# A change to a kernel

A Trainium2 kernel in raw Bass. Each change is traced through the code before it is run; then its result is given, and at the end why.

## The inputs

From the reference program:

~~~python
kernel_name = 'mk_xattn_ffn_d1_seqx_r4_3cb367'
~~~

The reference program's inputs, by name, type and shape:

~~~text
x: float32 [4, 1024, 256]
ctx_768: float32 [4, 77, 192]
mask_BxS2_bf1: bool [4, 77]
L0_xattn_Wq: float32 [256, 256]
L0_xattn_Wk: float32 [192, 256]
L0_xattn_Wv: float32 [192, 256]
L0_xattn_Wo: float32 [256, 256]
L0_ffn_shared_up: float32 [1024, 256]
L0_ffn_shared_gate: float32 [1024, 256]
L0_ffn_shared_down: float32 [256, 1024]
L0_ffn_routed_up: float32 [7, 1024, 256]
L0_ffn_routed_gate: float32 [7, 1024, 256]
L0_ffn_routed_down: float32 [7, 256, 1024]
L0_ffn_router_w: float32 [7, 256]
~~~

## The kernel

This version passes the check below. Parts that the changes do not touch are left out, as marked.

~~~python
import concourse.bass as bass
from concourse import mybir
from contextlib import ExitStack
F32 = mybir.dt.float32
F32R = mybir.dt.float32r
I32 = mybir.dt.int32
U8 = mybir.dt.uint8
BF16 = mybir.dt.bfloat16
ACT = mybir.ActivationFunctionType
ALU = mybir.AluOpType
AX = mybir.AxisListType
P = 128
B, N, D = 4, 1024, 256
M, DC = 77, 192
H, HD = 16, 16
F, E = 1024, 7
TOK = B * N
TILES = TOK // P
TPB_LOG = 3
KT = D // P
HH = H // 2
SC = HH * M
CH = -(-SC // P)
SP_ = CH * P
VW = HD + 1
FIRST_HEAD = [c * P // M for c in range(CH)]
HEADS_IN = [min(HH - 1, (c * P + P - 1) // M) - c * P // M + 1 for c in range(CH)]
HMAX = max(HEADS_IN)
BLK = 256
NBLK = TOK // BLK
FT = F // P
WCOLS = 3 * KT * F
EPS_LN = 1e-5
EPS_TOP = 1e-9
UNROLL = 4
LX = 3
PIECE = WCOLS // TILES
WCH = 1024
NW = WCOLS // WCH
CONST_LOADS, CTX_LOADS = 9, 8
def cut(o, n):
    return slice(o, o + n)
def bc(ap, axis, n):
    a = ap.unsqueeze(axis)
    return a.to_broadcast([n if k == axis else s for k, s in enumerate(a.shape)])
def program(nc, x, ctx_t, mask, mask_t, wq, wk, wv, wo, router, experts, ident, head_sel, val_sel, upper,
            expert_no, token_no, pads, out):
    xn2_d = nc.dram_tensor("xn2_d", (TOK + P, D), F32, kind="Internal").ap()
    x1_d = nc.dram_tensor("x1_d", (TOK, D), F32, kind="Internal").ap()
    val_d = nc.dram_tensor("val_d", (B, H * M, VW), F32, kind="Internal").ap()
    table_d = nc.dram_tensor("table_d", (E * TOK, 2), I32, kind="Internal").ap()
    with ExitStack() as stack:
        def sb(name, shape, dt=F32):
            return stack.enter_context(nc.sbuf_tensor(name, shape, dt))
        def sem(name):
            return stack.enter_context(nc.semaphore(name))
        def sems(name, n):
            return [sem(f"{name}{k}") for k in range(n)]
# ... lines 59 to 65 left out
        taken = {"A": 0, "B": 0}
        def part(phase, *shape):
            n = 1
            for k in shape:
                n *= k
            o = taken[phase]
            taken[phase] = o + n
            assert taken[phase] <= 5 * FT * P
            ap = arena[:, cut(o, n)]
            if len(shape) == 2:
                ap = ap.rearrange("p (a b) -> p a b", a=shape[0])
            return ap
# ... lines 78 to 96 left out
        attT = sb("attT", [P, KT, P])
# ... lines 98 to 100 left out
        logits = sb("logits", [P, TILES, E])
# ... lines 102 to 104 left out
        ones_b = sb("ones_b", [P, P], BF16)
        masks_b = sb("masks_b", [P, TILES, E], BF16)
        before_b = sb("before_b", [P, TILES, E], BF16)
        total_b = sb("total_b", [P, E], BF16)
        expert_s = sb("expert_s", [P, 2, E])
        token_s = sb("token_s", [P, TILES + 1], I32)
        pay = sb("pay", [P, 2, TILES, 2], I32)
# ... lines 112 to 114 left out
        def route_part(k):
            return keys_f[:, cut(k * TILES * E, TILES * E)].rearrange("p (t e) -> p t e", e=E)
        def route_col(k):
            return keys_f[:, cut(6 * TILES * E + k * TILES, TILES)]
        r_prob, r_sel, r_one, r_two, r_sum, r_pos = (route_part(k) for k in range(6))
        r_a, r_p1, r_p2, r_b, r_w = (route_col(k) for k in range(5))
# ... lines 121 to 129 left out
        ps = stack.enter_context(nc.psum_tensor("ps", [P, 8, 512], F32))
        S0, T0, T1, M1, M2 = 0, 4, 5, 6, 7
        XT_BANK, GATE, UP, Y_BANK, RANK = 0, 1, 3, 5, 7
# ... lines 133 to 153 left out
        pe_xt, pe_qp, pe_ot, pe_wo, pe_x2t, pe_r = (sem(n) for n in ("pe_xt", "pe_qp", "pe_ot", "pe_wo", "pe_x2t", "pe_r"))
        pe_s, pe_eta, pe_etb, pe_pv = (sems(n, 2) for n in ("pe_s", "pe_eta", "pe_etb", "pe_pv"))
        ac_xnt, ac_qt, ac_ont, ac_x2t = (sem(n) for n in ("ac_xnt", "ac_qt", "ac_ont", "ac_x2t"))
# ... lines 157 to 159 left out
        dv_shifted, ac_route, dv_masks, pe_rank, dv_pos, dv_counts, st_table = (sem(n) for n in ("dv_shifted", "ac_route", "dv_masks", "pe_rank", "dv_pos", "dv_counts", "st_table"))
        b_xin, b_x1, b_out, b_gather, b_slots_g, b_slots_s, b_add = (sem(n) for n in ("b_xin", "b_x1", "b_out", "b_gather", "b_slots_g", "b_slots_s", "b_add"))
        b_t, b_xhi, b_xlo, b_y, b_ysb = (sem(n) for n in ("b_t", "b_xhi", "b_xlo", "b_y", "b_ysb"))
        b_g, b_u, b_silu, b_h, b_hhi, b_hlo = (sems(n, 4) for n in ("b_g", "b_u", "b_silu", "b_h", "b_hhi", "b_hlo"))
        ld_raw, b_whi, b_wlo = sem("ld_raw"), sem("b_whi"), sem("b_wlo")
        waited = {name: sem(f"{name}_waited") for name in ("DVE", "Pool", "SP")}
        block = stack.enter_context(nc.Block())
        def phase_a(eng, step, first, last, with_batch=False):
            batch = lambda f: [f] if with_batch else []
            lo, hi = UNROLL, TILES - UNROLL
            for i in range(first, lo):
                step(i % UNROLL, lambda o, i=i: 0 <= i + o < TILES, lambda o, i=i: i + o, *batch(lambda o, i=i: (i + o) >> TPB_LOG))
            with eng.Fori(lo // UNROLL, hi // UNROLL) as u:
                t = u * UNROLL
                at = {o: eng.snap(t + o, min_val=lo + o, max_val=hi - UNROLL + o)
                      for o in range(-LX - 1, 2 * UNROLL)}
                if with_batch:
                    of_body = eng.snap(u >> 1, min_val=0, max_val=B - 1)
                    before = eng.snap((t - 1) >> TPB_LOG, min_val=0, max_val=B - 1)
                    batches = {-1: before, **{o: of_body for o in range(UNROLL)}}
                for j in range(UNROLL):
                    step(j, lambda o: True, lambda o, j=j: at[j + o], *batch(lambda o, j=j: batches[j + o]))
            for i in range(hi, last + 1):
                step(i % UNROLL, lambda o, i=i: 0 <= i + o < TILES, lambda o, i=i: i + o, *batch(lambda o, i=i: (i + o) >> TPB_LOG))
        def uses(tile, slot, ring):
            return ((tile - slot) >> (ring.bit_length() - 1)) + 1
        def routed(eng, begin, new_expert, finish):
            g = eng.alloc_register(f"{eng.engine.name}_g")
            def next_block(e, b, was, now):
                n = eng.snap(g, min_val=NBLK + 1, max_val=(E + 1) * NBLK - 1)
                begin(e, b, n, was, now)
                eng.reg_add(g, g, 1)
            def blocks(e, par):
                n = eng.value_load(counts[0:1, 0, bass.ds(e, 1)], min_val=1, max_val=NBLK)
                with eng.Fori(0, 5) as q:
                    with eng.If(q * 3 + 1 < n):
                        with eng.Fori(0, 3) as j:
                            b = eng.snap(q * 3 + j + 1, min_val=1, max_val=NBLK - 1)
                            with eng.If(b < n):
                                next_block(e, b, par, par)
                            eng.nop()
                    eng.nop()
            eng.wait_ge(dv_counts, 1)
            begin(0, 0, NBLK, 0, 1)
            eng.reg_mov(g, NBLK + 1)
            if new_expert:
                new_expert(0, 1, None)
            blocks(0, 1)
            with eng.Fori(0, (E - 1) // 2) as v:
                v = eng.snap(v, min_val=0, max_val=(E - 1) // 2 - 1)
                for k in range(2):
                    e = eng.snap(v * 2 + (1 + k), min_val=1 + k, max_val=E - 2 + k)
                    next_block(e, 0, 1 - k, k)
                    if new_expert:
                        new_expert(e, k, v)
                    blocks(e, k)
            finish(eng.snap(g, min_val=NBLK + E, max_val=(E + 1) * NBLK))
        def apart(eng):
            eng.sem_inc(waited[eng.engine.name], 1)
        def rows(ap, r, n=2):
            return ap[bass.ds(r, n * P), :].rearrange("(t p) d -> p t d", p=P)
        @block.sync
        def _(sp):
# ... lines 223 to 266 left out
            sp.wait_ge(po_wlo, TILES)
            sp.dma_start(raw[:], experts[1]).then_inc(ld_raw, 16)
            sp.wait_ge(b_t, 1)
            sp.dma_start(xin[:], rows(xn2_d, BLK)).then_inc(b_xin, 16)
# ... lines 271 to 278 left out
            sp.dma_start(rows(out, (NBLK - 2) * BLK), y[:]).then_inc(b_out, 16)
            sp.dma_start(x1b[:], rows(x1_d, (NBLK - 1) * BLK)).then_inc(b_x1, 16)
            last_row = sp.alloc_register("sp_last_row")
            def begin(e, b, g, was, now):
                if isinstance(g, int):
                    sp.wait_ge(st_table, 16 * 2 * TILES)
                    sp.dma_start(slots_g[:], rows(table_d, 0)).then_inc(b_slots_g, 16)
                    sp.wait_ge(b_ysb, NBLK)
                    sp.dma_start(rows(out, (NBLK - 1) * BLK), y[:]).then_inc(b_out, 16)
                    sp.reg_mov(last_row, 0)
                    return
                row = sp.snap(e * TOK + b * BLK, min_val=BLK, max_val=E * TOK - BLK)
                sp.wait_ge(b_gather, (g - NBLK) * 32)
                sp.dma_start(slots_g[:], rows(table_d, row)).then_inc(b_slots_g, 16)
                end(g)
                sp.reg_mov(last_row, row)
            def end(g):
                before = sp.snap(last_row, min_val=0, max_val=E * TOK - BLK)
                sp.wait_ge(b_add, (g - NBLK) * 32)
                sp.dma_start(slots_s[:], rows(table_d, before)).then_inc(b_slots_s, 16)
            def finish(g):
                end(g)
                sp.wait_ge(b_out, 16 * NBLK)
                sp.wait_ge(b_add, (g - NBLK) * 32 + 32)
                apart(sp)
            routed(sp, begin, None, finish)
        @block.gpsimd
        def _(po):
            def deviation(mv, s_eps, s_pow, s_dev, n):
                po.tensor_scalar(mv[:, 1:2], mv[:, 1:2], EPS_LN, None, ALU.add).then_inc(s_eps, 1)
                po.wait_ge(s_eps, n)
                po.tensor_tensor(mv[:, 1:2], mv[:, 1:2], power[:], ALU.pow).then_inc(s_pow, 1)
                po.wait_ge(s_pow, n)
                apart(po)
                po.tensor_scalar(mv[:, 2:3], mv[:, 0:1], mv[:, 1:2], -1.0, ALU.mult, ALU.mult).then_inc(s_dev, 1)
# ... lines 314 to 316 left out
            def step(s, has, tile):
# ... lines 318 to 325 left out
                if has(-2):
# ... lines 327 to 331 left out
                    po.tensor_tensor(w_lo[0][:, bass.ds(o, PIECE)], raw[:, bass.ds(o, PIECE)],
                                     w_hi[0][:, bass.ds(o, PIECE)].bitcast(F32), ALU.subtract).then_inc(po_wlo, 1)
            phase_a(po, step, -2, TILES + 1)
            po.wait_ge(dv_pos, 1)
            po.wait_ge(ld_pads, 16)
            for t in range(TILES):
                for k in range(2):
                    po.indirect_dma_start(out=table_d, out_offset=bass.IndirectOffsetOnAxis(ap=pos[:, k, t:t + 1], axis=0),
                                          in_=pay[:, k, t, :], in_offset=None).then_inc(st_table, 16)
            def begin(e, b, g, was, now):
                r = g - NBLK
                po.wait_ge(b_slots_g, r * 16 + 16)
                po.wait_ge(b_t, g)
                apart(po)
                for t in range(2):
                    po.indirect_dma_start(out=xin[:, t, :], out_offset=None, in_=xn2_d,
                                          in_offset=bass.IndirectOffsetOnAxis(ap=slots_g[:, t, 0:1], axis=0)).then_inc(b_gather, 16)
                if not isinstance(g, int):
                    add(g)
            def add(g):
                r = g - NBLK
                po.wait_ge(b_ysb, g)
                for t in range(2):
                    po.wait_ge(b_add, r * 32 + 16 * t)
                    apart(po)
                    po.indirect_dma_start(out=out, out_offset=bass.IndirectOffsetOnAxis(ap=slots_s[:, t, 0:1], axis=0),
                                          in_=y[:, t, :], in_offset=None, compute_op=ALU.add).then_inc(b_add, 16)
            def first_expert(e, par, v):
                if v is None:
                    po.wait_ge(b_out, 16 * NBLK)
                    po.wait_ge(st_zero, 32)
                    for t in range(2):
                        if t:
                            po.wait_ge(b_add, 16)
                        po.indirect_dma_start(out=out, out_offset=bass.IndirectOffsetOnAxis(ap=token_s[:, TILES:TILES + 1], axis=0),
                                              in_=zero[:], in_offset=None, compute_op=ALU.add).then_inc(b_add, 16)
            routed(po, begin, first_expert, add)
        @block.tensor
        def _(pe):
# ... lines 371 to 384 left out
            def transpose_probs(half):
                for c in range(CH):
                    bank, col = (T0, c * P) if c < 3 else (T1, (c - 3) * P)
                    i = nc.tensor.transpose(ps[:, bank, cut(col, P)], prob[:, half, cut(c * P, P)], ident_s[:])
                    if c == 2:
                        i.then_inc(pe_eta[half], 1)
                i.then_inc(pe_etb[half], 1)
            def attend(half, batch):
                for c in range(CH):
                    n = HEADS_IN[c] * VW
                    i = mm(ps[:, M2, cut((half * HH + FIRST_HEAD[c]) * VW, n)], probT[:, half, cut(c * P, P)],
                           vals[:, batch, half, cut(c * HMAX * VW, n)] if isinstance(batch, int) else
                           vals[:, bass.ds(batch, 1), half, cut(c * HMAX * VW, n)],
                           start=half == 0 and c == 0, stop=half == 1 and c == CH - 1, skip_group_check=True)
                i.then_inc(pe_pv[half], 1)
            def score(half, batch):
                for q in range(2):
                    n = SC // 2
                    i = mm(ps[:, S0 + 2 * half + q, 0:n], qT[:, half, :],
                           keys[:, batch, half, cut(q * n, n)] if isinstance(batch, int) else
                           keys[:, bass.ds(batch, 1), half, cut(q * n, n)], start=True, stop=True)
                i.then_inc(pe_s[half], 1)
            def transpose_rows(dst, src):
                for k in range(KT):
                    i = nc.tensor.transpose(dst[:, cut(k * P, P)], src[:, cut(k * P, P)], ident_s[:])
                return i
# ... lines 411 to 479 left out
            def transpose_block(g, wait):
                wait()
                if not (isinstance(g, int) and g == 0):
                    pe.wait_ge(b_xlo, g)
                for k in range(KT):
                    for t in range(2):
                        i = nc.tensor.transpose(ps[:, XT_BANK, cut(k * BLK + t * P, P)], xin[:, t, cut(k * P, P)], ident_s[:])
                i.then_inc(b_t, 1)
            def down(g, par):
                if not (isinstance(g, int) and g == 1):
                    pe.wait_ge(b_ysb, g - 1)
                for p in range(4):
                    pe.wait_ge(b_hhi[p], g)
                    pe.wait_ge(b_hlo[p], g)
                    for t in range(2):
                        for f in (2 * p, 2 * p + 1):
                            o = 2 * KT * F + f * D
                            for n, (a, w) in enumerate(((hid_hi, w_hi), (hid_lo, w_hi), (hid_hi, w_lo))):
                                i = mm(ps[:, Y_BANK + t, 0:D], a[:, f, cut(t * P, P)], w[par][:, cut(o, D)],
                                       start=f == 0 and n == 0, stop=f == FT - 1 and n == 2)
                i.then_inc(b_y, 1)
            def gate_up(g, par):
                pe.wait_ge(b_xlo, g + 1)
                for p in range(4):
                    if p >= 2:
                        pe.wait_ge(b_h[p - 2], g + 1)
                    for m, (bank, ready) in enumerate(((GATE + p % 2, b_g[p]), (UP + p % 2, b_u[p]))):
                        for f in range(2):
                            for k in range(KT):
                                o = (m * KT + k) * F + (2 * p + f) * P
                                for n, (w, a) in enumerate(((w_hi, xT_hi), (w_hi, xT_lo), (w_lo, xT_hi))):
                                    i = mm(ps[:, bank, cut(f * BLK, BLK)], w[par][:, cut(o, P)], a[:, k, :],
                                           start=k == 0 and n == 0, stop=k == KT - 1 and n == 2)
                        i.then_inc(ready, 1)
            def shared(g):
                transpose_block(g, lambda: pe.wait_ge(b_xin, g * 16 + 16))
                if not (isinstance(g, int) and g == 0):
                    down(g, 0)
                gate_up(g, 0)
            pe.wait_ge(po_wlo, TILES)
            shared(0)
            shared(1)
            pe.wait_ge(dv_masks, 1)
            mm(ps[:, RANK, 0:TILES * E], upper_s[:], masks_b[:].rearrange("p t e -> p (t e)"), start=True, stop=False)
            mm(ps[:, RANK, 0:TILES * E], ones_b[:], before_b[:].rearrange("p t e -> p (t e)"), start=False, stop=True)
            mm(ps[:, RANK, cut(TILES * E, E)], ones_b[:], total_b[:], start=True, stop=True).then_inc(pe_rank, 1)
            with pe.Fori(2, NBLK) as g:
                shared(pe.snap(g, min_val=2, max_val=NBLK - 1))
            def begin(e, b, g, was, now):
                transpose_block(g, lambda: pe.wait_ge(b_gather, (g - NBLK) * 32 + 32))
                down(g, was)
                if isinstance(b, int):
                    pe.wait_ge(b_wlo, (e + 1) * NW)
                gate_up(g, now)
            routed(pe, begin, None, lambda g: down(g, 1))
        @block.scalar
        def _(ac):
            for dst, src in ((ctx_s[:, 0, :], ctx_t[0:P, :]), (ctx_s[0:DC - P, 1, :], ctx_t[P:DC, :]),
# ... lines 538 to 540 left out
                             (mask_k[0:M, :], mask_t)):
                ac.dma_start(dst, src).then_inc(ld_ctx, 16)
            def copy(dst, src):
                return nc.scalar.activation(dst, src, ACT.Copy)
            def soften(half, n):
                ac.wait_ge(dv_sub[half], n)
                nc.scalar.activation(prob[:, half, 0:SC], prob[:, half, 0:SC], ACT.Exp, scale=HD ** -0.5).then_inc(ac_exp[half], 1)
            def probs_a(half, n):
                ac.wait_ge(pe_eta[half], n)
                copy(probT[:, half, 0:3 * P], ps[:, T0, 0:3 * P]).then_inc(ac_eta[half], 1)
            def normalise(dst, src, mv):
                return nc.scalar.activation(dst, src, ACT.Identity, bias=mv[:, 2:3], scale=mv[:, 1:2])
            def step(s, has, tile):
                if has(-1):
                    probs_a(1, tile(-1) + 1)
                if has(-LX):
                    ac.wait_ge(pe_x2t, tile(-LX) + 1)
                    copy(xn2T[:].rearrange("p k n -> p (k n)"), ps[:, M1, 0:D]).then_inc(ac_x2t, 1)
                if has(1):
                    ac.wait_ge(pe_xt, tile(1) + 1)
                    copy(xnT[:].rearrange("p k n -> p (k n)"), ps[:, M1, 0:D]).then_inc(ac_xnt, 1)
                if has(0):
                    soften(0, tile(0) + 1)
                if has(1):
                    ac.wait_ge(pe_qp, tile(1) + 1)
                    copy(qT[:].rearrange("p k n -> p (k n)"), ps[:, M1, D:2 * D]).then_inc(ac_qt, 1)
                if has(-2):
                    ac.wait_ge(po_dev2, tile(-2) + 1)
                    if has(-4):
                        ac.wait_ge(pe_x2t, tile(-4) + 1)
                        ac.wait_ge(st_xn2[s % 2], uses(tile(-4), s % 2, 2) * 16)
                    normalise(xn2[:, s % 2, :], x1[:, s % 2, :], mv2[:, s % 2, :]).then_inc(ac_xn2, 1)
                if has(-1):
                    ac.wait_ge(pe_ot, tile(-1) + 1)
                    copy(attT[:].rearrange("p k n -> p (k n)"), ps[:, T1, D:2 * D]).then_inc(ac_ont, 1)
                if has(0):
                    soften(1, tile(0) + 1)
                    probs_a(0, tile(0) + 1)
                if has(2):
                    ac.wait_ge(po_dev1, tile(2) + 1)
                    if has(0):
                        ac.wait_ge(pe_xt, tile(0) + 1)
                    normalise(xn[:, s % 2, :], xa[:, (s + 2) % UNROLL, :], mv1[:, s % 2, :]).then_inc(ac_xn, 1)
            phase_a(ac, step, -2, TILES + LX - 1)
            def act_block(g):
                ac.wait_ge(b_t, g + 1)
                copy(xT_hi[:].rearrange("p k n -> p (k n)"), ps[:, XT_BANK, :]).then_inc(b_xhi, 1)
                def high(p):
                    ac.wait_ge(b_h[p], g + 1)
                    copy(hid_hi[:, cut(2 * p, 2), :], hid[:, cut(2 * p, 2), :]).then_inc(b_hhi[p], 1)
                for p in range(4):
                    ac.wait_ge(b_g[p], g + 1)
                    if p >= 2:
                        ac.wait_ge(b_h[p - 2], g + 1)
                    nc.scalar.activation(gate[:, p % 2, :], ps[:, GATE + p % 2, :], ACT.Silu).then_inc(b_silu[p], 1)
                    if p:
                        high(p - 1)
                high(3)
            def high_weights(at, par):
                ac.wait_ge(ld_raw, at * 16)
                for c in range(NW):
                    copy(w_hi[par][:, cut(c * WCH, WCH)], raw[:, cut(c * WCH, WCH)]).then_inc(b_whi, 1)
            def load_raw(at):
                ac.wait_ge(b_wlo, (at - 1) * NW)
                if not isinstance(at, int):
                    at = nc.s_assert_within(at, 0, E, skip_runtime_bounds_check_because="the last body's load is left out")
                ac.dma_start(raw[:], experts[bass.ds(at, 1)].rearrange("a p n -> p (a n)")).then_inc(ld_raw, 16)
            act_block(0)
            high_weights(1, 1)
            load_raw(2)
            ac.wait_ge(dv_shifted, 1)
            nc.scalar.activation(r_prob, r_prob, ACT.Exp).then_inc(ac_route, 1)
            with ac.Fori(1, NBLK) as g:
                act_block(ac.snap(g, min_val=1, max_val=NBLK - 1))
            def new_expert(e, par, v):
                if v is None:
                    high_weights(e + 2, 1 - par)
                    load_raw(e + 3)
                elif par == 0:
                    high_weights(e + 2, 1)
                    with ac.If(v < 2):
                        load_raw(e + 3)
                    ac.nop()
                else:
                    with ac.If(v < 2):
                        high_weights(e + 2, 0)
                        load_raw(e + 3)
                    ac.nop()
            routed(ac, lambda e, b, g, was, now: act_block(g), new_expert, lambda g: None)
        @block.vector
        def _(dv):
            V = nc.vector
            links = [0]
            def link(i):
                links[0] += 1
                i.then_inc(dv_link, 1)
                dv.wait_ge(dv_link, links[0])
# ... lines 638 to 642 left out
            def key_values():
                dv.wait_ge(ld_ctx, 16 * CTX_LOADS)
                V.tensor_copy(keep_k[0:M], mask_k[0:M])
                link(V.tensor_copy(keep, mask_s[:]))
                V.tensor_scalar(drop, keep, -1.0, 1.0, ALU.mult, ALU.add)
                link(V.tensor_reduce(count, keep.rearrange("p (b k) -> p b k", b=B), AX.X, ALU.add))
                V.tensor_scalar(some, count, 1.0, None, ALU.min)
                link(V.tensor_scalar(count, count, 1.0, None, ALU.max))
                V.reciprocal(rcount, count)
                link(V.tensor_scalar(none, some, -1.0, 1.0, ALU.mult, ALU.add))
                link(V.tensor_tensor(keep_v[0:M], keep_k[0:M], none[0:M], ALU.max))
                dv.wait_ge(pe_keys, 1)
                for h in range(KT):
                    link(V.tensor_tensor(keys_m, ps[:, h, 0:B * M], keep, ALU.mult))
                    per_batch = keys_m.rearrange("p (b k) -> p b k", b=B)
                    link(V.tensor_reduce(ksum, per_batch, AX.X, ALU.add))
                    link(V.tensor_tensor(kmean, ksum, rcount, ALU.mult))
                    link(V.tensor_tensor(fill.rearrange("p (b k) -> p b k", b=B), drop.rearrange("p (b k) -> p b k", b=B),
                                         bc(kmean, 2, M), ALU.mult))
                    link(V.tensor_tensor(keys_m, keys_m, fill, ALU.add))
                    for b in range(B):
                        i = V.tensor_tensor(keys[:, b, h, :].rearrange("p (h k) -> p h k", h=HH),
                                            bc(keys_m[:, cut(b * M, M)], 1, HH), bc(head_s[:], 2, M), ALU.mult)
                    link(i)
                V.tensor_copy(scratch[:, 63:64], kmean[:, 0:1]).then_inc(dv_keys, 1)
                dv.wait_ge(pe_vals, 1)
                for b in range(B):
                    by_head = val_x[0:M, b, :].rearrange("k (h c) -> k h c", h=H)
                    V.tensor_scalar(by_head[:, :, 0:HD], ps[0:M, 2 + b, 0:D].rearrange("k (h c) -> k h c", h=H),
                                    keep_v[0:M, b:b + 1], None, ALU.mult)
                    i = V.tensor_copy(by_head[:, :, HD], keep_v[0:M, b:b + 1].to_broadcast([M, H]))
                i.then_inc(dv_valx, 1)
            def chunk_values():
                dv.wait_ge(ld_valc, 16 * B * KT * 2)
                for b in range(B):
                    for h in range(KT):
                        i = V.tensor_tensor(vals[:, b, h, :].rearrange("p (c j w) -> p c j w", c=CH, j=HMAX),
                                            bc(val_c[:, b, h], 2, HMAX), bc(valsel_s[:], 3, VW), ALU.mult)
                i.then_inc(dv_vals, 1)
            def norm_stats(src, stat, mv, s_bn, s_ag, n):
                V.bn_stats(stat, src).then_inc(s_bn, 1)
                dv.wait_ge(s_bn, n)
                apart(dv)
                V.bn_aggr(mv[:, 0:2], stat).then_inc(s_ag, 1)
# ... lines 687 to 694 left out
            def probs_b(half, n):
                dv.wait_ge(pe_etb[half], n)
                V.tensor_copy(probT[:, half, 3 * P:], ps[:, T1, 0:2 * P]).then_inc(dv_etb[half], 1)
            def step(s, has, tile):
# ... lines 699 to 720 left out
                if has(-1):
                    heads = ps[:, M2, 0:H * VW].rearrange("p (h c) -> p h c", h=H)
                    dv.wait_ge(pe_pv[1], tile(-1) + 1)
                    V.reciprocal(rsum[:], heads[:, :, HD]).then_inc(dv_rc, 1)
                    dv.wait_ge(dv_rc, tile(-1) + 1)
                    V.tensor_tensor(att[:].rearrange("p (h c) -> p h c", h=H), heads[:, :, 0:HD],
                                    bc(rsum[:], 2, HD), ALU.mult).then_inc(dv_norm, 1)
                if has(2):
                    n = tile(2) + 1
# ... lines 730 to 738 left out
            key_values()
            chunk_values()
            phase_a(dv, step, 0, TILES + LX)
            def block_of(g, finish):
                dv.wait_ge(b_xhi, g + 1)
                V.tensor_tensor(xT_lo[:].rearrange("p k n -> p (k n)"), ps[:, XT_BANK, :],
                                xT_hi[:].rearrange("p k n -> p (k n)").bitcast(F32), ALU.subtract).then_inc(b_xlo, 1)
                if finish:
                    finish(g)
                def low(p):
                    dv.wait_ge(b_hhi[p], g + 1)
                    pair = cut(2 * p, 2)
                    V.tensor_tensor(hid_lo[:, pair, :], hid[:, pair, :], hid_hi[:, pair, :].bitcast(F32),
                                    ALU.subtract).then_inc(b_hlo[p], 1)
                for p in range(4):
                    dv.wait_ge(b_silu[p], g + 1)
                    dv.wait_ge(b_u[p], g + 1)
                    V.tensor_tensor(hid[:, cut(2 * p, 2), :].rearrange("p f n -> p (f n)"), gate[:, p % 2, :],
                                    ps[:, UP + p % 2, :], ALU.mult).then_inc(b_h[p], 1)
                    if p:
                        low(p - 1)
                low(3)
            def end_shared(g):
                dv.wait_ge(b_y, g)
                dv.wait_ge(b_x1, g * 16)
                if not (isinstance(g, int) and g == 1):
                    dv.wait_ge(b_out, g * 16 - 16)
                V.tensor_tensor(y, ps[:, cut(Y_BANK, 2), 0:D], x1b, ALU.add).then_inc(b_ysb, 1)
            def end_routed(g):
                dv.wait_ge(b_y, g)
                dv.wait_ge(b_slots_s, (g - NBLK) * 16)
                dv.wait_ge(b_add, (g - NBLK) * 32)
                for t in range(2):
                    i = V.tensor_scalar(y[:, t, :], ps[:, Y_BANK + t, 0:D], slots_s[:, t, 1:2].bitcast(F32), None, ALU.mult)
                i.then_inc(b_ysb, 1)
            def low_weights(at, par):
                for c in range(NW):
                    dv.wait_ge(b_whi, (at - 1) * NW + c + 1)
                    V.tensor_tensor(w_lo[par][:, cut(c * WCH, WCH)], raw[:, cut(c * WCH, WCH)],
                                    w_hi[par][:, cut(c * WCH, WCH)].bitcast(F32), ALU.subtract).then_inc(b_wlo, 1)
            def choose():
                rank = bc(expert_s[:, 1, :], 1, TILES)
                link(V.tensor_reduce(r_a, logits[:], AX.X, ALU.max))
                V.tensor_tensor(r_prob, logits[:], bc(r_a, 2, E), ALU.subtract).then_inc(dv_shifted, 1)
                dv.wait_ge(ac_route, 1)
                link(V.tensor_reduce(r_a, r_prob, AX.X, ALU.add))
                link(V.reciprocal(r_b, r_a))
                link(V.tensor_tensor(r_prob, r_prob, bc(r_b, 2, E), ALU.mult))
                for top, one in ((r_p1, r_one), (r_p2, r_two)):
                    link(V.tensor_reduce(top, r_prob, AX.X, ALU.max))
                    link(V.tensor_tensor(r_sel, r_prob, bc(top, 2, E), ALU.is_equal))
                    link(V.tensor_tensor(r_sel, r_sel, rank, ALU.mult))
                    link(V.tensor_reduce(r_a, r_sel, AX.X, ALU.max))
                    link(V.tensor_tensor(one, rank, bc(r_a, 2, E), ALU.is_equal))
                    if one is r_one:
                        link(V.scalar_tensor_tensor(r_prob, one, -2.0, r_prob, ALU.mult, ALU.add))
                link(V.tensor_tensor(r_a, r_p1, r_p2, ALU.add))
                link(V.tensor_scalar(r_a, r_a, EPS_TOP, None, ALU.add))
                link(V.reciprocal(r_b, r_a))
                for k, top in enumerate((r_p1, r_p2)):
                    V.tensor_tensor(pay[:, k, :, 1].bitcast(F32), top, r_b, ALU.mult)
                    V.tensor_copy(pay[:, k, :, 0], token_s[:, 0:TILES])
                link(V.tensor_tensor(masks_b[:], r_one, r_two, ALU.add))
                for e in range(E):
                    i = V.tensor_tensor_scan(r_sum[:, :, e], ones_b[:, 0:TILES], masks_b[:, :, e], 0.0, ALU.mult, ALU.add)
                link(i)
                V.tensor_copy(total_b[:], r_sum[:, TILES - 1, :])
                V.tensor_tensor(before_b[:], r_sum, masks_b[:], ALU.subtract).then_inc(dv_masks, 1)
            def place():
                dv.wait_ge(pe_rank, 1)
                link(V.tensor_tensor(r_pos, ps[:, RANK, 0:TILES * E].rearrange("p (t e) -> p t e", e=E),
                                     bc(expert_s[:, 0, :], 1, TILES), ALU.add))
                for k, one in enumerate((r_one, r_two)):
                    link(V.tensor_tensor(r_sel, r_pos, one, ALU.mult))
                    link(V.tensor_reduce(r_a, r_sel, AX.X, ALU.add))
                    link(V.tensor_copy(pos[:, k, :], r_a))
                link(V.tensor_scalar(counts[0:1, 1, 0:E], ps[0:1, RANK, cut(TILES * E, E)], float(BLK - 1), None, ALU.add))
                link(V.tensor_single_scalar(counts[0:1, 2, 0:E], counts[0:1, 1, 0:E], BLK.bit_length() - 1, ALU.arith_shift_right))
                V.tensor_scalar(counts[0:1, 0, 0:E], counts[0:1, 2, 0:E], 1, None, ALU.max).then_inc(dv_counts, 1)
                V.tensor_copy(r_a[:, 0:1], r_b[:, 0:1]).then_inc(dv_pos, 1)
            block_of(0, None)
            low_weights(1, 1)
            choose()
            block_of(1, end_shared)
            place()
            with dv.Fori(2, NBLK) as g:
                block_of(dv.snap(g, min_val=2, max_val=NBLK - 1), end_shared)
            def begin(e, b, g, was, now):
                block_of(g, end_shared if isinstance(g, int) else end_routed)
            def new_expert(e, par, v):
                if v is None:
                    low_weights(e + 2, 0)
                    dv.wait_ge(b_out, 16 * NBLK)
                elif par == 0:
                    low_weights(e + 2, 1)
                else:
                    with dv.If(v < 2):
                        low_weights(e + 2, 0)
                    dv.nop()
            routed(dv, begin, new_expert, end_routed)
def kernel(**inputs):
    import numpy as np
    import concourse.bacc as bacc
    from concourse.bass_utils import run_bass_kernel_spmd
    def rows_on_partitions(w):
        return w.reshape(-1, P, w.shape[-1]).transpose(1, 0, 2)
    def expert(gate, up, down):
        return np.concatenate([rows_on_partitions(w.T).reshape(P, -1) for w in (gate, up, down)], axis=1)
    i = {k: np.asarray(v) for k, v in inputs.items()}
    experts = [expert(i["L0_ffn_shared_gate"], i["L0_ffn_shared_up"], i["L0_ffn_shared_down"])]
    experts += [expert(i["L0_ffn_routed_gate"][e], i["L0_ffn_routed_up"][e], i["L0_ffn_routed_down"][e]) for e in range(E)]
    row = np.arange(SP_).reshape(CH, P)
    slot = np.arange(E * TOK)
    arrays = {
        "x": i["x"].reshape(TOK, D),
        "ctx_t": i["ctx_768"].reshape(B * M, DC).T,
        "mask": i["mask_BxS2_bf1"].view(np.uint8),
        "mask_t": i["mask_BxS2_bf1"].view(np.uint8).T,
        "wq": rows_on_partitions(i["L0_xattn_Wq"]),
        "wk": i["L0_xattn_Wk"],
        "wv": i["L0_xattn_Wv"],
        "wo": rows_on_partitions(i["L0_xattn_Wo"]),
        "router": rows_on_partitions(i["L0_ffn_router_w"].T),
        "experts": np.stack(experts),
        "ident": np.eye(P, dtype=np.float32),
        "head_sel": (np.arange(P)[:, None] // HD == np.arange(HH)).astype(np.float32),
        "val_sel": np.stack([((row // M - np.array(FIRST_HEAD)[:, None] == j) & (row < SC)).T for j in range(HMAX)],
                            axis=2).astype(np.float32),
        "upper": (np.arange(P)[:, None] < np.arange(P)).astype(np.float32),
        "expert_no": np.broadcast_to(np.stack([np.arange(E) * TOK, E - np.arange(E)]), (P, 2, E)).astype(np.float32),
        "token_no": (np.arange(TILES + 1) * P + np.arange(P)[:, None]).astype(np.int32),
        "pads": np.stack([TOK + slot % P, 0 * slot], axis=1).astype(np.int32),
    }
    nc = bacc.Bacc("TRN2", target_bir_lowering=False, num_devices=1)
    feeds, args = {}, []
    for name, a in arrays.items():
        feeds[f"in_{name}"] = np.ascontiguousarray(a)
        args.append(nc.dram_tensor(f"in_{name}", a.shape, mybir.dt.from_np(a.dtype), kind="ExternalInput").ap())
    args.append(nc.dram_tensor("out_rows", (TOK + P, D), F32, kind="ExternalOutput").ap())
    program(nc, *args)
    result = run_bass_kernel_spmd(nc, [feeds], core_ids=[0])
    return result.results[0]["out_rows"][:TOK].reshape(B, N, D)
~~~

## The check

Each version is built for the chip and then run in the instruction-level simulator with its race detector on. The run must end, and the outputs must be finite and agree with the reference within bounds. A version can fail by a data race, a semaphore race, a deadlock, NaN or inf, wrong values, a read of memory that it has not written, or a refusal by the build. The simulator fills memory that was never written with NaN and refuses most reads of bytes that still belong to an earlier tile.

## Change 1, to the kernel above

~~~diff
--- before.py
+++ after.py
@@ -37,7 +37,9 @@
 PIECE = WCOLS // TILES
 WCH = 1024
 NW = WCOLS // WCH
+GU_CHUNKS = 2 * KT * F // WCH
 CONST_LOADS, CTX_LOADS = 9, 8
+ROUTE_AT = 3
 def cut(o, n):
     return slice(o, o + n)
 def bc(ap, axis, n):
@@ -185,9 +187,9 @@
             return ((tile - slot) >> (ring.bit_length() - 1)) + 1
         def routed(eng, begin, new_expert, finish):
             g = eng.alloc_register(f"{eng.engine.name}_g")
-            def next_block(e, b, was, now):
+            def next_block(e, b, was, now, v=None):
                 n = eng.snap(g, min_val=NBLK + 1, max_val=(E + 1) * NBLK - 1)
-                begin(e, b, n, was, now)
+                begin(e, b, n, was, now, v)
                 eng.reg_add(g, g, 1)
             def blocks(e, par):
                 n = eng.value_load(counts[0:1, 0, bass.ds(e, 1)], min_val=1, max_val=NBLK)
@@ -200,7 +202,7 @@
                             eng.nop()
                     eng.nop()
             eng.wait_ge(dv_counts, 1)
-            begin(0, 0, NBLK, 0, 1)
+            begin(0, 0, NBLK, 0, 1, None)
             eng.reg_mov(g, NBLK + 1)
             if new_expert:
                 new_expert(0, 1, None)
@@ -209,7 +211,7 @@
                 v = eng.snap(v, min_val=0, max_val=(E - 1) // 2 - 1)
                 for k in range(2):
                     e = eng.snap(v * 2 + (1 + k), min_val=1 + k, max_val=E - 2 + k)
-                    next_block(e, 0, 1 - k, k)
+                    next_block(e, 0, 1 - k, k, v)
                     if new_expert:
                         new_expert(e, k, v)
                     blocks(e, k)
@@ -279,7 +281,7 @@
             sp.dma_start(rows(out, (NBLK - 2) * BLK), y[:]).then_inc(b_out, 16)
             sp.dma_start(x1b[:], rows(x1_d, (NBLK - 1) * BLK)).then_inc(b_x1, 16)
             last_row = sp.alloc_register("sp_last_row")
-            def begin(e, b, g, was, now):
+            def begin(e, b, g, was, now, v):
                 if isinstance(g, int):
                     sp.wait_ge(st_table, 16 * 2 * TILES)
                     sp.dma_start(slots_g[:], rows(table_d, 0)).then_inc(b_slots_g, 16)
@@ -338,7 +340,7 @@
                 for k in range(2):
                     po.indirect_dma_start(out=table_d, out_offset=bass.IndirectOffsetOnAxis(ap=pos[:, k, t:t + 1], axis=0),
                                           in_=pay[:, k, t, :], in_offset=None).then_inc(st_table, 16)
-            def begin(e, b, g, was, now):
+            def begin(e, b, g, was, now, v):
                 r = g - NBLK
                 po.wait_ge(b_slots_g, r * 16 + 16)
                 po.wait_ge(b_t, g)
@@ -517,15 +519,16 @@
                     down(g, 0)
                 gate_up(g, 0)
             pe.wait_ge(po_wlo, TILES)
-            shared(0)
-            shared(1)
+            for g in range(ROUTE_AT):
+                shared(g)
             pe.wait_ge(dv_masks, 1)
             mm(ps[:, RANK, 0:TILES * E], upper_s[:], masks_b[:].rearrange("p t e -> p (t e)"), start=True, stop=False)
             mm(ps[:, RANK, 0:TILES * E], ones_b[:], before_b[:].rearrange("p t e -> p (t e)"), start=False, stop=True)
             mm(ps[:, RANK, cut(TILES * E, E)], ones_b[:], total_b[:], start=True, stop=True).then_inc(pe_rank, 1)
-            with pe.Fori(2, NBLK) as g:
-                shared(pe.snap(g, min_val=2, max_val=NBLK - 1))
-            def begin(e, b, g, was, now):
+            shared(ROUTE_AT)
+            with pe.Fori(ROUTE_AT + 1, NBLK) as g:
+                shared(pe.snap(g, min_val=ROUTE_AT + 1, max_val=NBLK - 1))
+            def begin(e, b, g, was, now, v):
                 transpose_block(g, lambda: pe.wait_ge(b_gather, (g - NBLK) * 32 + 32))
                 down(g, was)
                 if isinstance(b, int):
@@ -564,15 +567,15 @@
                 if has(1):
                     ac.wait_ge(pe_qp, tile(1) + 1)
                     copy(qT[:].rearrange("p k n -> p (k n)"), ps[:, M1, D:2 * D]).then_inc(ac_qt, 1)
+                if has(-1):
+                    ac.wait_ge(pe_ot, tile(-1) + 1)
+                    copy(attT[:].rearrange("p k n -> p (k n)"), ps[:, T1, D:2 * D]).then_inc(ac_ont, 1)
                 if has(-2):
                     ac.wait_ge(po_dev2, tile(-2) + 1)
                     if has(-4):
                         ac.wait_ge(pe_x2t, tile(-4) + 1)
                         ac.wait_ge(st_xn2[s % 2], uses(tile(-4), s % 2, 2) * 16)
                     normalise(xn2[:, s % 2, :], x1[:, s % 2, :], mv2[:, s % 2, :]).then_inc(ac_xn2, 1)
-                if has(-1):
-                    ac.wait_ge(pe_ot, tile(-1) + 1)
-                    copy(attT[:].rearrange("p k n -> p (k n)"), ps[:, T1, D:2 * D]).then_inc(ac_ont, 1)
                 if has(0):
                     soften(1, tile(0) + 1)
                     probs_a(0, tile(0) + 1)
@@ -582,9 +585,11 @@
                         ac.wait_ge(pe_xt, tile(0) + 1)
                     normalise(xn[:, s % 2, :], xa[:, (s + 2) % UNROLL, :], mv1[:, s % 2, :]).then_inc(ac_xn, 1)
             phase_a(ac, step, -2, TILES + LX - 1)
-            def act_block(g):
+            def act_block(g, early=None, late=None):
                 ac.wait_ge(b_t, g + 1)
                 copy(xT_hi[:].rearrange("p k n -> p (k n)"), ps[:, XT_BANK, :]).then_inc(b_xhi, 1)
+                if early:
+                    early()
                 def high(p):
                     ac.wait_ge(b_h[p], g + 1)
                     copy(hid_hi[:, cut(2 * p, 2), :], hid[:, cut(2 * p, 2), :]).then_inc(b_hhi[p], 1)
@@ -595,38 +600,59 @@
                     nc.scalar.activation(gate[:, p % 2, :], ps[:, GATE + p % 2, :], ACT.Silu).then_inc(b_silu[p], 1)
                     if p:
                         high(p - 1)
+                    if late:
+                        late(p)
                 high(3)
-            def high_weights(at, par):
-                ac.wait_ge(ld_raw, at * 16)
-                for c in range(NW):
+            def high_weights(par, chunks):
+                for c in chunks:
                     copy(w_hi[par][:, cut(c * WCH, WCH)], raw[:, cut(c * WCH, WCH)]).then_inc(b_whi, 1)
             def load_raw(at):
                 ac.wait_ge(b_wlo, (at - 1) * NW)
                 if not isinstance(at, int):
                     at = nc.s_assert_within(at, 0, E, skip_runtime_bounds_check_because="the last body's load is left out")
                 ac.dma_start(raw[:], experts[bass.ds(at, 1)].rearrange("a p n -> p (a n)")).then_inc(ld_raw, 16)
-            act_block(0)
-            high_weights(1, 1)
+            def soften_routes(p):
+                if p == 0:
+                    ac.wait_ge(dv_shifted, 1)
+                    nc.scalar.activation(r_prob, r_prob, ACT.Exp).then_inc(ac_route, 1)
+            def first_weights():
+                ac.wait_ge(ld_raw, 16)
+                high_weights(1, range(NW))
+            act_block(0, late=soften_routes)
+            act_block(1)
+            act_block(2, early=first_weights)
             load_raw(2)
-            ac.wait_ge(dv_shifted, 1)
-            nc.scalar.activation(r_prob, r_prob, ACT.Exp).then_inc(ac_route, 1)
-            with ac.Fori(1, NBLK) as g:
-                act_block(ac.snap(g, min_val=1, max_val=NBLK - 1))
-            def new_expert(e, par, v):
+            with ac.Fori(ROUTE_AT, NBLK) as g:
+                act_block(ac.snap(g, min_val=ROUTE_AT, max_val=NBLK - 1))
+            def begin(e, b, g, was, now, v):
+                if not (isinstance(b, int) and b == 0):
+                    return act_block(g)
+                unless_last = v is not None and now == 1
+                def guarded(part):
+                    if unless_last:
+                        with ac.If(v < (E - 1) // 2 - 1):
+                            part()
+                        ac.nop()
+                    else:
+                        part()
+                def early():
+                    ac.wait_ge(ld_raw, (e + 2) * 16)
+                    ac.wait_ge(b_u[3], g)
+                    high_weights(was, range(GU_CHUNKS))
+                def late(p):
+                    if p == 1:
+                        def part():
+                            ac.wait_ge(b_y, g)
+                            high_weights(was, range(GU_CHUNKS, NW))
+                        guarded(part)
+                act_block(g, early=lambda: guarded(early), late=late)
                 if v is None:
-                    high_weights(e + 2, 1 - par)
                     load_raw(e + 3)
-                elif par == 0:
-                    high_weights(e + 2, 1)
-                    with ac.If(v < 2):
+                else:
+                    with ac.If(v < (E - 1) // 2 - 1):
                         load_raw(e + 3)
                     ac.nop()
-                else:
-                    with ac.If(v < 2):
-                        high_weights(e + 2, 0)
-                        load_raw(e + 3)
-                    ac.nop()
-            routed(ac, lambda e, b, g, was, now: act_block(g), new_expert, lambda g: None)
+            routed(ac, begin, None, lambda g: None)
         @block.vector
         def _(dv):
             V = nc.vector
@@ -739,10 +765,12 @@
             key_values()
             chunk_values()
             phase_a(dv, step, 0, TILES + LX)
-            def block_of(g, finish):
+            def block_of(g, finish, early=None, late=None):
                 dv.wait_ge(b_xhi, g + 1)
                 V.tensor_tensor(xT_lo[:].rearrange("p k n -> p (k n)"), ps[:, XT_BANK, :],
                                 xT_hi[:].rearrange("p k n -> p (k n)").bitcast(F32), ALU.subtract).then_inc(b_xlo, 1)
+                if early:
+                    early()
                 if finish:
                     finish(g)
                 def low(p):
@@ -757,6 +785,8 @@
                                     ps[:, UP + p % 2, :], ALU.mult).then_inc(b_h[p], 1)
                     if p:
                         low(p - 1)
+                    if late:
+                        late(p)
                 low(3)
             def end_shared(g):
                 dv.wait_ge(b_y, g)
@@ -771,39 +801,47 @@
                 for t in range(2):
                     i = V.tensor_scalar(y[:, t, :], ps[:, Y_BANK + t, 0:D], slots_s[:, t, 1:2].bitcast(F32), None, ALU.mult)
                 i.then_inc(b_ysb, 1)
-            def low_weights(at, par):
-                for c in range(NW):
+            def low_weights(at, par, chunks):
+                for c in chunks:
                     dv.wait_ge(b_whi, (at - 1) * NW + c + 1)
                     V.tensor_tensor(w_lo[par][:, cut(c * WCH, WCH)], raw[:, cut(c * WCH, WCH)],
                                     w_hi[par][:, cut(c * WCH, WCH)].bitcast(F32), ALU.subtract).then_inc(b_wlo, 1)
-            def choose():
-                rank = bc(expert_s[:, 1, :], 1, TILES)
-                link(V.tensor_reduce(r_a, logits[:], AX.X, ALU.max))
-                V.tensor_tensor(r_prob, logits[:], bc(r_a, 2, E), ALU.subtract).then_inc(dv_shifted, 1)
-                dv.wait_ge(ac_route, 1)
-                link(V.tensor_reduce(r_a, r_prob, AX.X, ALU.add))
-                link(V.reciprocal(r_b, r_a))
-                link(V.tensor_tensor(r_prob, r_prob, bc(r_b, 2, E), ALU.mult))
-                for top, one in ((r_p1, r_one), (r_p2, r_two)):
-                    link(V.tensor_reduce(top, r_prob, AX.X, ALU.max))
-                    link(V.tensor_tensor(r_sel, r_prob, bc(top, 2, E), ALU.is_equal))
-                    link(V.tensor_tensor(r_sel, r_sel, rank, ALU.mult))
-                    link(V.tensor_reduce(r_a, r_sel, AX.X, ALU.max))
-                    link(V.tensor_tensor(one, rank, bc(r_a, 2, E), ALU.is_equal))
-                    if one is r_one:
-                        link(V.scalar_tensor_tensor(r_prob, one, -2.0, r_prob, ALU.mult, ALU.add))
-                link(V.tensor_tensor(r_a, r_p1, r_p2, ALU.add))
-                link(V.tensor_scalar(r_a, r_a, EPS_TOP, None, ALU.add))
-                link(V.reciprocal(r_b, r_a))
-                for k, top in enumerate((r_p1, r_p2)):
-                    V.tensor_tensor(pay[:, k, :, 1].bitcast(F32), top, r_b, ALU.mult)
-                    V.tensor_copy(pay[:, k, :, 0], token_s[:, 0:TILES])
-                link(V.tensor_tensor(masks_b[:], r_one, r_two, ALU.add))
-                for e in range(E):
-                    i = V.tensor_tensor_scan(r_sum[:, :, e], ones_b[:, 0:TILES], masks_b[:, :, e], 0.0, ALU.mult, ALU.add)
-                link(i)
-                V.tensor_copy(total_b[:], r_sum[:, TILES - 1, :])
-                V.tensor_tensor(before_b[:], r_sum, masks_b[:], ALU.subtract).then_inc(dv_masks, 1)
+            rank = bc(expert_s[:, 1, :], 1, TILES)
+            def best(top, one):
+                link(V.tensor_reduce(top, r_prob, AX.X, ALU.max))
+                link(V.tensor_tensor(r_sel, r_prob, bc(top, 2, E), ALU.is_equal))
+                link(V.tensor_tensor(r_sel, r_sel, rank, ALU.mult))
+                link(V.tensor_reduce(r_a, r_sel, AX.X, ALU.max))
+                link(V.tensor_tensor(one, rank, bc(r_a, 2, E), ALU.is_equal))
+            def choose_first(p):
+                if p == 0:
+                    link(V.tensor_reduce(r_a, logits[:], AX.X, ALU.max))
+                    V.tensor_tensor(r_prob, logits[:], bc(r_a, 2, E), ALU.subtract).then_inc(dv_shifted, 1)
+                if p == 2:
+                    dv.wait_ge(ac_route, 1)
+                    link(V.tensor_reduce(r_a, r_prob, AX.X, ALU.add))
+                    link(V.reciprocal(r_b, r_a))
+                    link(V.tensor_tensor(r_prob, r_prob, bc(r_b, 2, E), ALU.mult))
+                if p == 3:
+                    best(r_p1, r_one)
+            def choose_second(p):
+                if p == 0:
+                    link(V.scalar_tensor_tensor(r_prob, r_one, -2.0, r_prob, ALU.mult, ALU.add))
+                    best(r_p2, r_two)
+                if p == 1:
+                    link(V.tensor_tensor(r_a, r_p1, r_p2, ALU.add))
+                    link(V.tensor_scalar(r_a, r_a, EPS_TOP, None, ALU.add))
+                    link(V.reciprocal(r_b, r_a))
+                    for k, top in enumerate((r_p1, r_p2)):
+                        V.tensor_tensor(pay[:, k, :, 1].bitcast(F32), top, r_b, ALU.mult)
+                        V.tensor_copy(pay[:, k, :, 0], token_s[:, 0:TILES])
+                    link(V.tensor_tensor(masks_b[:], r_one, r_two, ALU.add))
+                if p == 2:
+                    for e in range(E):
+                        i = V.tensor_tensor_scan(r_sum[:, :, e], ones_b[:, 0:TILES], masks_b[:, :, e], 0.0, ALU.mult, ALU.add)
+                    link(i)
+                    V.tensor_copy(total_b[:], r_sum[:, TILES - 1, :])
+                    V.tensor_tensor(before_b[:], r_sum, masks_b[:], ALU.subtract).then_inc(dv_masks, 1)
             def place():
                 dv.wait_ge(pe_rank, 1)
                 link(V.tensor_tensor(r_pos, ps[:, RANK, 0:TILES * E].rearrange("p (t e) -> p t e", e=E),
@@ -816,25 +854,32 @@
                 link(V.tensor_single_scalar(counts[0:1, 2, 0:E], counts[0:1, 1, 0:E], BLK.bit_length() - 1, ALU.arith_shift_right))
                 V.tensor_scalar(counts[0:1, 0, 0:E], counts[0:1, 2, 0:E], 1, None, ALU.max).then_inc(dv_counts, 1)
                 V.tensor_copy(r_a[:, 0:1], r_b[:, 0:1]).then_inc(dv_pos, 1)
-            block_of(0, None)
-            low_weights(1, 1)
-            choose()
-            block_of(1, end_shared)
-            place()
-            with dv.Fori(2, NBLK) as g:
-                block_of(dv.snap(g, min_val=2, max_val=NBLK - 1), end_shared)
-            def begin(e, b, g, was, now):
-                block_of(g, end_shared if isinstance(g, int) else end_routed)
+            block_of(0, None, late=choose_first)
+            block_of(1, end_shared, late=choose_second)
+            block_of(2, end_shared, early=lambda: low_weights(1, 1, range(GU_CHUNKS)),
+                     late=lambda p: low_weights(1, 1, range(GU_CHUNKS, NW)) if p == 1 else None)
+            block_of(ROUTE_AT, end_shared, early=place)
+            with dv.Fori(ROUTE_AT + 1, NBLK) as g:
+                block_of(dv.snap(g, min_val=ROUTE_AT + 1, max_val=NBLK - 1), end_shared)
+            def begin(e, b, g, was, now, v):
+                finish = end_shared if isinstance(g, int) else end_routed
+                if not (isinstance(b, int) and b == 0):
+                    return block_of(g, finish)
+                unless_last = v is not None and now == 1
+                def guarded(part):
+                    if unless_last:
+                        with dv.If(v < (E - 1) // 2 - 1):
+                            part()
+                        dv.nop()
+                    else:
+                        part()
+                def late(p):
+                    if p == 1:
+                        guarded(lambda: low_weights(e + 2, was, range(GU_CHUNKS, NW)))
+                block_of(g, finish, early=lambda: guarded(lambda: low_weights(e + 2, was, range(GU_CHUNKS))), late=late)
             def new_expert(e, par, v):
                 if v is None:
-                    low_weights(e + 2, 0)
                     dv.wait_ge(b_out, 16 * NBLK)
-                elif par == 0:
-                    low_weights(e + 2, 1)
-                else:
-                    with dv.If(v < 2):
-                        low_weights(e + 2, 0)
-                    dv.nop()
             routed(dv, begin, new_expert, end_routed)
 def kernel(**inputs):
     import numpy as np
~~~

### Trace

1. The diff in order.
- Constants `GU_CHUNKS = 2*KT*F // WCH` = 4 and `ROUTE_AT = 3`; NW is 6144/1024 = 6.
- `routed`: `begin` takes a sixth argument `v`, set only for the first block of experts 1 to 6. The signatures on SP and Pool follow.
- Tensor: `shared(0..2)`, then the RANK matmuls (bank 7), then `shared(3)`, then the loop from 4.
- Scalar, phase A: the copy to `attT` moves ahead of the `xn2` normalise (T1, `ac_ont`, `ac_xn2`).
- Scalar, blocks: `early`/`late` hooks. `w_hi` chunks are written inside a block, waiting on `ld_raw`, `b_u[3]`, `b_y`. The route Exp sits inside block 0, the first weights in block 2.
- Vector: the same hooks. `choose` is split over blocks 0 and 1, `low_weights(1,1)` goes into block 2, `place` into block 3, routed `low_weights` into the first block of each expert.

2. Call shapes. `next_block(e, b, par, par)` leaves `v=None`; `begin(0, 0, NBLK, 0, 1, None)` has six arguments. All five engines' `begin` accept six. Scalar now passes `new_expert=None`, which `if new_expert:` tolerates. In `blocks`, `b` is a snapped value, so `isinstance(b, int) and b == 0` selects first blocks only.

3. Phase A swap. Could Scalar stall at `ac.wait_ge(pe_ot, tile(-1) + 1)` because the tensor engine first needs `ac_xn2` for tile t-2? `pe_ot` of t-1 follows `dv_norm` of t-1, which follows `pe_pv[1]` of t-1, fed by `probs_a(1, tile(-1)+1)` at the top of the same step. The xn2 transpose that Scalar awaits in this step is for tile t-3 (`pe_x2t, tile(-LX) + 1`), whose normalise was issued one step earlier. The result for t-2 is first wanted there in the next step. The tensor step itself is left out, so its exact order cannot be read, but the printed Scalar waits show no need for t-2 earlier.

4. Does anything take `ac_ont` as proof that xn2 of t-2 is finished? The buffers that normalise uses are `x1[:, s % 2]`, `mv2[:, s % 2]` and `xn2[:, s % 2]`. What follows `ac_ont(t-1)` would write x1 for t-1, the other slot; the same slot was last used by t-3, normalised a step before. For T1, the copy still waits for `pe_ot` and still raises `ac_ont`; only `ac_xn2` changes sides. The printed lines give no collision.

5. Block 0, routing. Scalar runs Silu 0, then `soften_routes(0)` waits `dv_shifted`. Vector at p=0 needs `b_silu[0]` and `b_u[0]`, writes hid pair 0, then reduces `logits` and raises `dv_shifted`. Neither needs Silu 1, so no cycle. Vector at p=1 needs `b_silu[1]`, issued after the Exp; at p=2 it waits `ac_route`, already issued. Are the last phase A logits visible at this read? `b_silu[0]` for block 0 follows gate_up(0), which waits `b_xlo` raised by the later Vector instruction, and Vector is strict FIFO. The keys space under `r_prob` is likewise finished with: gate_up(0) comes after the tensor engine's phase A.

6. Split values. Block 0 p=3 leaves `r_p1` and `r_one`, each under `link`. Block 1 p=0 does the scalar_tensor_tensor with -2.0 and `best(r_p2, r_two)`; p=1 forms `r_b`, `pay`, `masks_b`; p=2 the scan, `total_b`, `before_b`, `dv_masks`. `r_one`, `r_two` and `r_b` survive to `place`: nothing between them writes the route parts. Every link is traced once, outside a runtime loop, so `links[0]` agrees with the semaphore.

7. RANK and `place`. The tensor engine waits `dv_masks` after shared(2). Vector raises it in block 1, before block 2, so it is not behind something RANK must feed. Vector's block 3 `place` waits `pe_rank` after `b_xlo` of block 3; that needs `b_t` 4, issued after the RANK matmuls. end_shared(3) follows `place`; down(3) needs `b_ysb` 2, raised in block 2. No circular wait. Bank 7 is not touched by GATE 1-2, UP 3-4, Y 5-6 or XT 0.

8. First weights. Scalar block 2 waits `ld_raw` 16 and makes six `b_whi`. Vector early takes chunks 0-3 at `b_whi` 1..4, late p=1 takes 4,5 at 5,6. `load_raw(2)` waits `b_wlo` 6, which follows all reads of `raw` by both engines. `w[1]` is first read at e=0 after `b_wlo` ≥ 6.

9. Overwriting `w[was]`. For e=0, g=16, was=0: chunks 0-3 cover columns 0-4095, exactly the gate and up columns; down starts at `2 * KT * F` = 4096. Question: can the tensor engine still be reading 0-4095? `ac.wait_ge(b_u[3], g)` needs 16 increments, blocks 0..15; `b_u[3]` is the last product of gate_up, and MATMULs complete in program order, as the Trainium skill states for TensorE. Vector's `w_lo` write follows `b_whi`, hence this wait too. The down columns are read by `down(16, 0)`; `ac.wait_ge(b_y, g)` with 16 closes it, `b_y` being raised first by down(1). Later blocks of the expert use `par`, the other buffer.

10. Progress in that block. Tensor: transpose(16) → `b_t` 17; down(16,0) needs `b_hhi`/`b_hlo` 16 and `b_ysb` 15, all from earlier blocks; then `b_wlo` (e+1)*6 = 6. Scalar early waits `ld_raw` 32, from `load_raw(2)`, a DMA already issued, and `b_u[3]` 16. Vector early waits `b_whi` 7..10. Then Vector's finish waits `b_y` 16, independent of this. Scalar p=1: Silu 1, high(0), then `b_y` and chunks 4,5; Vector p=1: hid, low(0), `b_whi` 11,12. Gate_up p=2 needs `b_h[0]`, already given. It advances. After the block, `load_raw(3)` waits `b_wlo` 12.

11. Middle trip e=3 (v=1, k=0, was=1, now=0): loads at=5 into w[1]; `ld_raw` 80; `b_whi` 25..30; load_raw(6) waits `b_wlo` 30. Expert 3 itself holds at=4 in w[0], matching `b_wlo` 24. Even a one-block expert finishes at=e+2 within its only block, so expert e+1 finds its count.

12. Last trips. e=5 (v=2, k=0): at=7 into w[1], unguarded; load_raw(8) is skipped by v<2. e=6 (v=2, k=1, now=1): both hooks are guarded by v<2 on both engines, and the tensor engine waits `b_wlo` 42, met by at=7 (7*6). For v=1, k=1, e=4: at=6, load_raw(7), a valid index. The guards on Scalar and Vector agree, so `b_whi` and `b_wlo` stay in step.

13. Waits removed with the old `new_expert`: the `ld_raw` wait reappears in `early` and in `first_weights`. Vector keeps `b_out` 16*16 in `new_expert(0)`, ahead of the first end_routed. On Scalar, `b_u[3]` and `b_y` replace the ordering which the finished block used to give.

14. New operands: none of a new shape or memory. The weight copies go SBUF to SBUF, no PSUM bank gains a reader, and no space is added. All waits are monotone thresholds with one incrementing engine or DMA stream; loads of `raw` are serial through `b_wlo`.

15. Weighing. The riskiest new access is the early write of `w_hi[was]` while block g is live; it is closed by `b_u[3] >= g` for gate/up and `b_y >= g` for down. The residual doubt is the phase A swap beside left-out tensor and Vector lines. A pass is the forecast.

Verdict before the run: it passes the check (chance of passing: 88 in 100).

### Result

The version passed the check.

## Why change 1 passed

A near version deadlocked:

~~~text
DeadlockException: Deadlock detected!
simulate(): machine quiescent with 6 timeline(s) still parked — deadlock:
  Core 0: ACT waits for an instruction of its own.
  The program has branches, so an instruction said to be still to come may never run.
  Core 0: ACT is stuck at I-5000 (EventSemaphore, just before kernel.py:547): ld_raw (Sem215) is 112 and must be >= 128. ACT I-4910 (DMACopy, kernel.py:613) adds 16 on each pass of its loop, and ACT is stuck in that loop at I-5000; 1 more instruction would add to it.
[cut]
~~~

From that version to this one:

~~~diff
--- before.py
+++ after.py
@@ -628,5 +628,5 @@
                 if not (isinstance(b, int) and b == 0):
                     return act_block(g)
-                unless_last = v is not None and now == 0
+                unless_last = v is not None and now == 1
                 def guarded(part):
                     if unless_last:
@@ -866,5 +866,5 @@
                 if not (isinstance(b, int) and b == 0):
                     return block_of(g, finish)
-                unless_last = v is not None and now == 0
+                unless_last = v is not None and now == 1
                 def guarded(part):
                     if unless_last:
~~~

The rule comes from the kernel's code: seven routed experts mean seven loads into `raw`, one from SP and the rest from `load_raw`, so `ld_raw` never passes 7 × 16 = 112. Scalar's `early` hook waits for `(e + 2) * 16`, so it may run only for e up to 5.

The fragile place is `unless_last = v is not None and now == 1`. In the last trip (v = 2), k = 0 is e = 5 with `now` 0: it must run and wait for load 7 (112), which e = 4 issued. k = 1 is e = 6 with `now` 1: it must be skipped by `v < (E - 1) // 2 - 1`.

With `now == 0` the guard sits on the wrong half. At e = 5 the hook is skipped; at e = 6 it runs unguarded and Scalar waits for 8 × 16 = 128. The message reports exactly that: `ld_raw` is 112 and must be >= 128, with ACT holding the instruction that would add. The load for index 8 is itself left out by `v < 2`. The message names ACT's wait directly, so the cause is well pinned. In the tensor engine's `pe.wait_ge(b_wlo, (e + 1) * NW)` the 42 for e = 6 would not be reached either (not named in the message shown).

On a chip. No chip run of this version is shown, and a pass in the simulator leaves that open.

The trace in hindsight. The forecast was right. Step 12 decided it: the hooks for load 7 run unguarded at e = 5, the hooks at e = 6 are guarded, and `b_wlo` 42 is 7 × 6.

Step 6 is false in "nothing between them writes the route parts": the scan writes `r_sum`; `r_one`, `r_two` and `r_b` do survive.

Step 14 is false in "one incrementing engine or DMA stream": SP and ACT both raise `ld_raw`, kept serial by `b_wlo`.

Steps 3, 4, 5 and 6 rested partly on left-out lines (the engine steps, the writer of `logits`); the pass settles them for the simulator.

To carry over. When weight loading moves inside a software-pipelined expert loop, evaluate the skip condition for each half of the last trip and compare the largest wait it lets through with the number of loads ever issued.
